# A change to a kernel

A Trainium2 kernel in raw Bass. Each change is traced through the code before it is run; then its result is given, and at the end why.

## The inputs

From the reference program:

~~~python
kernel_name = 'mk_flamingo_gated_d2_seqx_r2_8e8914'
~~~

The reference program's inputs, by name, type and shape:

~~~text
x: float32 [2, 2048, 512]
ctx_1024: float32 [2, 154, 512]
mask_Bx1xSxS2_ik1: int32 [2, 1, 2048, 154]
g_xattn: float32 [2]
g_ffn: float32 [2]
L0_xattn_wq: float32 [512, 512]
L0_xattn_wk: float32 [512, 512]
L0_xattn_wv: float32 [512, 512]
L0_xattn_wo: float32 [512, 512]
L0_xattn_bq: float32 [512]
L0_xattn_bk: float32 [512]
L0_xattn_bv: float32 [512]
L0_xattn_bo: float32 [512]
L0_ffn_gate_w: float32 [512, 64]
L0_ffn_shared_gate_w: float32 [512, 1]
L0_ffn_shared_gate_up_w: float32 [512, 2048]
L0_ffn_shared_down_w: float32 [1024, 512]
L0_ffn_expert_gate_up_w: float32 [64, 512, 512]
L0_ffn_expert_down_w: float32 [64, 256, 512]
L1_xattn_wq: float32 [512, 512]
L1_xattn_wk: float32 [512, 512]
L1_xattn_wv: float32 [512, 512]
L1_ffn_W_Q: float32 [512, 512]
L1_ffn_W_K: float32 [512, 512]
L1_ffn_W_O: float32 [512, 512]
L1_ffn_W_inv: float32 [512, 512]
L1_ffn_V_fwd: float32 [8, 512, 64]
L1_ffn_W_fwd: float32 [8, 512, 64]
L1_ffn_U_fwd: float32 [8, 512, 64]
L1_ffn_b_fwd: float32 [8, 512]
L1_ffn_V_inv: float32 [8, 512, 64]
L1_ffn_W_inv_exp: float32 [8, 512, 64]
L1_ffn_U_inv: float32 [8, 512, 64]
L1_ffn_b_inv: float32 [8, 512]
L1_ffn_router_w1: float32 [512, 512]
L1_ffn_router_b1: float32 [512]
L1_ffn_router_w2: float32 [8, 512]
L1_ffn_router_b2: float32 [8]
L1_ffn_alpha_bi: float32 []
L1_ffn_expert_bias: float32 [8]
~~~

## The kernel

This version passes the check below. Parts that the changes do not touch are left out, as marked.

~~~python
from contextlib import ExitStack
from itertools import count
import concourse.bass as bass
from concourse import mybir
F32, F16, BF16 = mybir.dt.float32, mybir.dt.float16, mybir.dt.bfloat16
U32, I32 = mybir.dt.uint32, mybir.dt.int32
ALU, ACT = mybir.AluOpType, mybir.ActivationFunctionType
AX = mybir.AxisListType
P = 128
D = 512
KT = D // P
BATCH, SEQ, CTX = 2, 2048, 154
T = BATCH * SEQ
BLK = 512
TPB = BLK // P
NBB = SEQ // BLK
NB = BATCH * NBB
HEADS, HD = 16, 32
HH = HEADS // 2
REM = CTX - P
HG = P // HD
E, TOPK, CAP = 64, 8, 256
SLOTS = E * CAP
EI = 256
IS = 1024
FB = IS // P
RH, KE, RR = 512, 8, 64
KR = KE * RR
# ... lines 29 to 32 left out
def semaphores(nc, ctx, tag, names):
    return {n: ctx.enter_context(nc.semaphore(f"{tag}_{n}")) for n in names.split()}
def stage_end(nc, s):
    nc.all_engine_barrier()
    for sem in s.values():
        nc.sync.sem_clear(sem)
    nc.all_engine_barrier()
def split3(nc, out, lhs, rhs, ks, start=True, stop=True):
    n = len(ks)
    for i, k in enumerate(ks):
        for j, (a, b) in enumerate(TERMS):
            mm = nc.tensor.matmul(out, lhs(a, k), rhs(b, k), start=start and i == 0 and j == 0,
# ... lines 45 to 51 stand in the diff
        self.x = [sb(f"x{i}", [P, TPB, D], F32) for i in range(nx)]
        self.z = [sb(f"z{i}", [P, D], F32) for i in range(2)]
        self.zs = [sb(f"zs{i}", [P, 2, D], F16) for i in range(2)]
        self.zT = [sb(f"zT{i}", [P, 2, KT, BLK], F16) for i in range(nturned)]
        self.stats = sb("stats", [P, TPB, 6], F32)
# ... lines 57 to 62 stand in the diff
        return self.zT[b % self.nturned]
    def landed(self, b):
        return self.s[f"x_in{b % self.nx}"], 16 * (b // self.nx + 1)
    def sync_load(self, b, src):
        self.nc.sync.dma_start(
            self.block(b)[:, :, :], src[b * BLK:(b + 1) * BLK, :].rearrange("(t p) d -> p t d", p=P)
        ).then_inc(self.s[f"x_in{b % self.nx}"], 16)
    def vector_stats(self, b):
        v, s, x = self.nc.vector, self.s, self.block(b)
        v.wait_ge(*self.landed(b))
        for t in range(TPB):
            st = v.bn_stats(self.stats[:, t, :], x[:, t, :])
        st.then_inc(s["stat"], 1)
        v.wait_ge(s["stat"], b + 1)
        for t in range(TPB):
            ag = v.bn_aggr(self.mv[:, t, :], self.stats[:, t, :])
        ag.then_inc(s["mv"], 1)
    def scalar_deviation(self, b):
        a, s = self.nc.scalar, self.s
        a.wait_ge(s["mv"], b + 1)
        a.activation(self.sd[:, :], self.mv[:, :, 1], ACT.Sqrt, bias=self.K.eps[:, 0:1]).then_inc(s["sd"], 1)
    def vector_rstd(self, b):
        v, s = self.nc.vector, self.s
        v.wait_ge(s["sd"], b + 1)
        v.reciprocal(self.rstd[:, :], self.sd[:, :]).then_inc(s["rstd"], 1)
    def vector_z(self, n):
        v, s = self.nc.vector, self.s
        b, t = divmod(n, TPB)
        v.wait_ge(s["rstd"], b + 1)
        if n >= 2:
            v.wait_ge(s["lo"], n - 1)
        v.tensor_scalar(self.z[n % 2][:, :], self.block(b)[:, t, :], self.mv[:, t, 0:1], self.rstd[:, t:t + 1],
                        ALU.subtract, ALU.mult).then_inc(s["z"], 1)
    def scalar_high(self, n):
        a, s = self.nc.scalar, self.s
        a.wait_ge(s["z"], n + 1)
        if n >= 2:
            a.wait_ge(s["turned"], n - 1)
        a.copy(self.zs[n % 2][:, 0, :], self.z[n % 2][:, :]).then_inc(s["hi"], 1)
    def vector_low(self, n):
        v, s = self.nc.vector, self.s
        v.wait_ge(s["hi"], n + 1)
        v.tensor_tensor(self.zs[n % 2][:, 1, :], self.z[n % 2][:, :], self.zs[n % 2][:, 0, :],
                        ALU.subtract).then_inc(s["lo"], 1)
    def halves_in(self, bank):
        return bank[:, :].bitcast(F16).rearrange("p (h k n) -> p h k n", h=2, k=KT)
    def tensor_turn(self, n, bank):
        t_, s = self.nc.tensor, self.s
        t_.wait_ge(s["lo"], n + 1)
        out = self.halves_in(bank)
        for h in range(2):
            for k in range(KT):
                mm = t_.transpose(out[:, h, k, :], self.zs[n % 2][:, h, k * P:(k + 1) * P], self.K.id16[:, :])
        mm.then_inc(s["turned"], 1)
    def turn_out(self, n):
        return self.s["odd" if n % 2 else "even"], n // 2 + 1
    def tile_out(self, n):
        return self.turned(n // TPB)[:, :, :, (n % TPB) * P:(n % TPB + 1) * P]
    def scalar_turned(self, n, bank):
        a, s = self.nc.scalar, self.s
        a.wait_ge(s["turned"], n + 1)
        a.copy(self.tile_out(n), self.halves_in(bank)).then_inc(s["even"], 1)
    def vector_turned(self, n, bank):
        v, s = self.nc.vector, self.s
        v.wait_ge(s["turned"], n + 1)
        v.tensor_copy(self.tile_out(n), self.halves_in(bank)).then_inc(s["odd"], 1)
    def tensor_block(self, b):
        self.nc.tensor.wait_ge(self.s["even"], 2 * b + 2)
        self.nc.tensor.wait_ge(self.s["odd"], 2 * b + 2)
def place(h):
    return (h % HG) * (HH // HG) + h // HG
class Consts:
    pass
def constants(nc, ctx, I):
    K = Consts()
    sb = lambda n, s, d: ctx.enter_context(nc.sbuf_tensor(n, s, d))
    K.id32, K.id16, K.eps = sb("id32", [P, P], F32), sb("id16", [P, P], F16), sb("eps", [P, 1], F32)
    K.gates, K.tg, K.tgw = sb("gates", [P, 4], F32), sb("tg", [P, 4], F32), sb("tgw", [P, 4], F32)
    K.idle = sb("idle", [P, 2], F32)
    with ExitStack() as own:
# ... lines 143 to 157 left out
        def vector():
# ... lines 159 to 162 left out
            nc.vector.tensor_scalar(K.tgw[:, :], K.tg[:, :], 1.0 / WS, None, ALU.mult)
# ... lines 164 to 166 left out
        vector()
        stage_end(nc, s)
    return K
def attention(nc, K, I, layer, src, dst):
    L0 = layer == 0
    tag = f"at{layer}"
# ... lines 173 to 193 stand in the diff
        qT = [sb(f"qT{i}", [P, KT, BLK], F32) for i in range(2)]
        sc = [sb(f"s{i}", [P, HH, CTX], F32) for i in range(NS)]
        prob = [sb(f"p{i}", [P, HH * (P + HD)], F32) for i in range(2)]
        pT = [sb(f"pT{i}", [P, HH + 2, BLK], F32) for i in range(2)]
        mx, sm, rs = ([sb(f"{n}{i}", [P, HH], F32) for i in range(3)] for n in ("mx", "sm", "rs"))
        wk_d, wv_d, wq_d = (I[f"L{layer}_xattn_{n}"].rearrange("(k p) m -> p k m", p=P) for n in ("wkT", "wvT", "wqT"))
        if L0:
# ... lines 201 to 203 left out
            bv, bo, tbo = sb("bv", [P, D], F32), sb("bo", [P, D], F32), sb("tbo", [P, D], F32)
            limi = sb("mi", [P, TPB, CTX], I32)
            lim = [sb(f"lim{i}", [P, TPB, CTX], F32) for i in range(2)]
            ctxb = (sb("ctx", [P, KT, CTX + P], F32), oT[:, :, :, :].bitcast(F32).rearrange("p h k n -> p (h k) n")
                    .rearrange("p (k a) n -> p k (a n)", a=2))
        else:
            oF = sb("oF", [P, KT, BLK], F32)
            ctxb = (oF, sb("ctx", [P, KT, CTX + P], F32))
        kctx, rctx = [c[:, :, 0:CTX] for c in ctxb], [c[:, :, CTX:CTX + P] for c in ctxb]
        def prologue():
            def sync():
                nc.sync.dma_start(qT[0][:, :, :], wq_d).then_inc(s["w_in"], 16)
                nc.sync.dma_start(wk[:, :, :], wk_d).then_inc(s["wk_in"], 16)
                nc.sync.dma_start(wv[:, :, :], wv_d).then_inc(s["wv_in"], 16)
                if L0:
                    nc.sync.dma_start(qT[1][:, :, :], I["L0_xattn_woT"].rearrange("(k p) m -> p k m", p=P)
# ... lines 220 to 224 left out
                    for to, n in ((bv, "bv"), (bo, "bo")):
                        nc.sync.dma_start(to[:, :], I[f"L0_xattn_{n}"].rearrange("(a n) -> a n", a=1)
                                          .broadcast_to([P, D])).then_inc(s["bias_in"], 16)
                nc.sync.wait_ge(s["wk_in"], 16)
                nc.sync.wait_ge(s["wv_in"], 16)
            def scalar():
                nc.scalar.wait_ge(s["w_in"], 16)
                nc.scalar.activation(wq[:, 0, :, :], qT[0][:, :, :], ACT.Copy, scale=WS).then_inc(s["w_hi"], 1)
                if L0:
                    nc.scalar.wait_ge(s["wo_in"], 16)
                    nc.scalar.activation(wo[:, 0, :, :], qT[1][:, :, :], ACT.Copy, scale=WS).then_inc(s["w_hi"], 1)
            def vector():
                v = nc.vector
                v.wait_ge(s["w_hi"], 1)
                v.scalar_tensor_tensor(wq[:, 1, :, :], qT[0][:, :, :], WS, wq[:, 0, :, :], ALU.mult, ALU.subtract)
                if L0:
                    v.wait_ge(s["w_hi"], 2)
                    v.scalar_tensor_tensor(wo[:, 1, :, :], qT[1][:, :, :], WS, wo[:, 0, :, :], ALU.mult, ALU.subtract)
                    v.wait_ge(s["bias_in"], 64)
                    v.tensor_scalar(bqs[:, :], bq[:, :], HD ** -0.5, None, ALU.mult)
                    v.tensor_scalar(tbo[:, :], bo[:, :], K.tg[:, 0:1], None, ALU.mult)
                for g in range(BATCH):
                    v.memset(VR[g][:, :, :], 0.0)
            def gpsimd():
                for buf in prob:
                    nc.gpsimd.memset(buf[:, :], 0.0)
            sync()
            scalar()
# ... lines 253 to 307 stand in the diff
                e.wait_ge(s[f"kctx_in{g}"], 16)
                for m in range(KT):
                    out = bank(("k", g, m), (s["k_out"], KT * g + m + 1))
                    for i in range(KT):
                        mm = e.matmul(out[:, 0:CTX], wk[:, i, m * P:(m + 1) * P], kctx[g][:, i, :],
                                      start=(i == 0), stop=(i == KT - 1))
                    mm.then_inc(s["k_mm"], 1)
            def piece(what, B, k):
                if what == "turn":
                    n = B * TPB + k
                    nrm.tensor_turn(n, bank(("turn", n), nrm.turn_out(n)))
                elif what == "project":
                    if k == 0:
                        nrm.tensor_block(B)
                    out = bank(("q", B, k), (s["q_out"], KT * B + k + 1))
                    split3(nc, out[:, :], lambda h, i: wq[:, h, i, k * P:(k + 1) * P],
                           lambda h, i: nrm.turned(B)[:, h, i, :], range(KT)).then_inc(s["q_mm"], 1)
                elif what == "keys":
                    keys(B)
                elif what == "value_rows":
                    if k:
                        e.wait_ge(s[f"rctx_in{B}"], 16)
                    out = bank(("v", B, k), (s["v_out"], 2 * B + k + 1))
                    for i in range(KT):
                        mm = e.matmul(out[:, :], rctx[B][:, i, :] if k else kctx[B][:, i, 0:P], wv[:, i, :],
                                      start=(i == 0), stop=(i == KT - 1))
                    mm.then_inc(s["v_mm"], 1)
                elif what == "values":
                    u, gi = k
                    n = 4 * B + 2 * u + gi
# ... lines 338 to 345 stand in the diff
                    for j in range(HG):
                        o = grp * P + j * HD
                        e.matmul(out[j * HD:(j + 1) * HD, :], V[g][:, o:o + HD], ptb[:, place(gi * HG + j), :],
                                 start=True, stop=False)
                    for j in range(HG):
                        mm = e.matmul(out[j * HD:(j + 1) * HD, :], VR[g][:, grp, j * HD:(j + 1) * HD], ptb[:, HH + gi, :],
                                      start=False, stop=True)
                    mm.then_inc(s["o_mm"], 1)
                elif what == "finish":
                    n = B * TPB + k
                    if k == 0:
                        e.wait_ge(s["o_lo" if L0 else "o_hi"], 4 * B + 4)
                    out = bank(("f", n), (s["x_out"], n + 1))
                    if L0:
                        mm = split3(nc, out[:, :], lambda h, i: oT[:, h, i, k * P:(k + 1) * P],
                                    lambda h, i: wo[:, h, i, :], range(KT))
                    else:
                        for i in range(KT):
                            mm = e.transpose(out[:, i * P:(i + 1) * P], oF[:, i, k * P:(k + 1) * P], K.id32[:, :])
                    mm.then_inc(s["f_mm"], 1)
            keys(0)
            for what in plan[-1]:
                piece(*what)
            for n in range(STEPS):
                if n < UNITS:
                    i = n
                    B, u, t = i // UPB, i // TPB % 2, i % TPB
                    if i % (NBB * UPB) == 0:
# ... lines 374 to 393 stand in the diff
            scale = HD ** -0.5 / WS
            def piece(what, B, k):
                n = B * TPB + k if what in ("prepare", "turn") else 0
                if what == "stats":
                    nrm.scalar_deviation(B)
                elif what == "prepare":
                    nrm.scalar_high(n)
                elif what == "turn" and n % 2 == 0:
                    if B:
                        e.wait_ge(s["q_mm"], KT * B)
                    nrm.scalar_turned(n, bank_of["turn", n])
                elif what == "project":
                    e.wait_ge(s["q_mm"], KT * B + k + 1)
                    if k == 0 and B >= 2:
                        e.wait_ge(s["s_mm"], UPB * (B - 1))
                    src_ = bank_of["q", B, k]
                    if L0:
                        q = e.activation(qT[B % 2][:, k, :], src_[:, :], ACT.Identity, bias=bqs[:, k:k + 1], scale=scale)
                    else:
                        q = e.activation(qT[B % 2][:, k, :], src_[:, :], ACT.Copy, scale=scale)
                    q.then_inc(s["q_out"], 1)
                elif what == "values":
                    u, gi = k
                    n = 4 * B + 2 * u + gi
                    if (u, gi) == (0, 0) and B:
                        e.wait_ge(s["f_mm"], TPB * B)
                    if n == 0:
                        e.wait_ge(s["v_mm"], 2 * BATCH)
# ... lines 422 to 451 stand in the diff
            e = nc.vector
            own, step = s["own"], own_steps
            def piece(what, B, k):
                n = B * TPB + k if what in ("prepare", "low", "turn", "finish") else 0
                if what == "stats":
                    nrm.vector_stats(B)
                    nrm.vector_rstd(B)
                elif what == "prepare":
                    nrm.vector_z(n)
                elif what == "low":
                    nrm.vector_low(n)
                elif what == "turn" and n % 2:
                    if B:
                        e.wait_ge(s["q_mm"], KT * B)
                    nrm.vector_turned(n, bank_of["turn", n])
                elif what == "limits":
                    l = lim[B % 2]
                    e.wait_ge(s["mask_in"], 16 * (B + 1))
                    if B >= 2:
                        e.wait_ge(s["clip"], UPB * (B - 1))
                    e.tensor_scalar(l[:, :, :], limi[:, :, :], 0.0, None, ALU.not_equal).then_inc(s["lim_got"], 1)
                    e.wait_ge(s["lim_got"], B + 1)
                    e.tensor_scalar(l[:, :, :], l[:, :, :], 1e30, -1e30, ALU.mult, ALU.add).then_inc(own, 1)
                    e.wait_ge(own, next(step))
                    e.tensor_scalar(l[:, :, :], l[:, :, :], 100.0, None, ALU.add).then_inc(own, 1)
                    e.wait_ge(own, next(step))
                elif what == "keys":
                    keys(B)
                elif what == "value_rows":
                    e.wait_ge(s["v_mm"], 2 * B + k + 1)
                    rows_ = bank_of["v", B, k]
                    if k == 0:
                        if L0:
                            e.tensor_tensor(V[B][:, :], rows_[:, :], bv[:, :], ALU.add).then_inc(s["v_out"], 1)
                        else:
                            e.tensor_copy(V[B][:, :], rows_[:, :]).then_inc(s["v_out"], 1)
                    else:
                        for h in range(HG):
                            rows = slice(HD * h, HD * h + HD)
# ... lines 491 to 497 left out
                        out.then_inc(s["v_out"], 1)
                elif what == "values" and L0:
                    u, gi = k
# ... lines 501 to 506 left out
                elif what == "finish":
# ... lines 508 to 511 left out
                    e.scalar_tensor_tensor(x[:, k, :], bank_of["f", n][:, :],
                                           K.tgw[:, 0:1] if L0 else K.tg[:, 1:2], x[:, k, :],
                                           ALU.mult, ALU.add).then_inc(s["x_out"], 1)
            def keys(g):
                for m in range(KT):
                    e.wait_ge(s["k_mm"], KT * g + m + 1)
                    src_ = bank_of["k", g, m]
                    if L0:
                        o = e.tensor_scalar(KTn[g][:, m, :], src_[:, 0:CTX], bk[:, m:m + 1], None, ALU.add)
                    else:
                        o = e.tensor_copy(KTn[g][:, m, :], src_[:, 0:CTX])
                    o.then_inc(s["k_out"], 1)
            keys(0)
# ... lines 525 to 542 stand in the diff
                        e.scalar_tensor_tensor(sc[i % NS][:, :, :], S[:, :, 0:CTX], -100.0,
# ... lines 544 to 569 stand in the diff
                    e.tensor_tensor(x[:, k, :], x[:, k, :], tbo[:, :], ALU.add).then_inc(s["x_bias"], 1)
            for what in plan[-1]:
                piece(*what)
            for n in range(STEPS):
                if 0 <= n - lag - 1 < UNITS:
                    i = n - lag - 1
                    pb, sb_, rb = prob[i % 2], sc[i % NS], rs[i % 3]
                    if i >= 2:
                        e.wait_ge(s["p_mm"], 3 * (i - 2) + 3)
                    e.wait_ge(s["rsum"], i + 1)
                    main = pb[:, 0:HH * P].rearrange("p (h n) -> p h n", h=HH)
                    rem = pb[:, HH * P:].rearrange("p (j r n) -> p r j n", r=HG, n=HD)
                    srem = sb_[:, :, P:CTX].rearrange("p (r j) n -> p r j n", r=HG)
                    rrem = rb[:, :].rearrange("p (r j) -> p r j", r=HG)[:, :, :, None]
                    e.tensor_tensor(main, sb_[:, :, 0:P], rb[:, :, None].broadcast_to([P, HH, P]), ALU.mult)
                    e.tensor_tensor(rem[:, :, :, 0:REM], srem, rrem.broadcast_to([P, HG, HH // HG, REM]), ALU.mult
                                    ).then_inc(s["prob"], 1)
                for what in plan[n]:
                    piece(*what)
        def sync():
            e = nc.sync
            def piece(what, B, k):
# ... lines 592 to 597 stand in the diff
                            e.wait_ge(s["lim_got"], B)
                        e.dma_start(limi[:, :, :], I["mask"][B * BLK:(B + 1) * BLK, :]
                                    .rearrange("(t p) n -> p t n", p=P)).then_inc(s["mask_in"], 16)
                elif what == "finish" and k == TPB - 1:
                    e.wait_ge(s["x_out"], TPB * B + TPB)
                    e.dma_start(dst[B * BLK:(B + 1) * BLK, :].rearrange("(t p) d -> p t d", p=P),
                                nrm.block(B)[:, :, :]).then_inc(s[f"st{B % NX}"], 16)
            for g in range(BATCH):
                e.dma_start(kctx[g], I["ctxT"][g, :, :].rearrange("(k p) n -> p k n", p=P)).then_inc(s[f"kctx_in{g}"], 16)
                e.dma_start(rctx[g], I["ctxR"][g, :, :].rearrange("(k p) n -> p k n", p=P)).then_inc(s[f"rctx_in{g}"], 16)
            piece("load", 0, 0)
            for what in plan[-1]:
                piece(*what)
            for n in range(STEPS):
# ... lines 612 to 618 stand in the diff
        scalar()
        vector()
        gpsimd()
        sync()
        stage_end(nc, s)
def shared_and_route(nc, K, I, src, dst, zrows, ids, outer):
    NX = 3
    with ExitStack() as ctx:
        sb = lambda n, s_, d: ctx.enter_context(nc.sbuf_tensor(f"sh_{n}", s_, d))
        ps = lambda n, s_: ctx.enter_context(nc.psum_tensor(f"sh_{n}", s_, F32))
        s = semaphores(nc, ctx, "sh", Norm.SEMS + " st0 st1 st2 zst0 zst1 cleared ids_in w_in0 w_in1 w_in2 w_hi w_lo tri iota own"
                       " lg_mm lg_sub ex_out sg_out chosen pos_mm pos_far pos_set route gu_mm silu a ahi alo f_mm x_out")
        scat = [outer.enter_context(nc.semaphore(f"sh_scat{i}")) for i in range(2)]
        gen = [ps(f"g{i}", [P, 512]) for i in range(3)]
        gu = [ps(f"gu{i}", [P, 2, 512]) for i in range(2)]
        LG = ps("LG", [P, TPB, E + 1])
        nrm = Norm(nc, ctx, "sh", s, K, nx=NX)
# ... lines 636 to 648 left out
        M = sb("M", [P, TPB, E], BF16)
        top, idx, idxf = sb("top", [P, TPB, TOPK], F32), sb("idx", [P, TPB, TOPK], U32), sb("idxf", [P, TPB, TOPK], F32)
        mx, sm, rs = sb("mx", [P, TPB], F32), sb("sm", [P, TPB], F32), sb("rs", [P, TPB], F32)
# ... lines 652 to 664 left out
        def prologue():
            def sync():
                for n, (src_, _) in enumerate(pieces):
                    if n >= NX:
                        nc.sync.wait_ge(s["w_lo"], n - NX + 1)
                    nc.sync.dma_start(staged[n], src_).then_inc(s[f"w_in{n % NX}"], 16)
# ... lines 671 to 673 left out
            def scalar():
                for n, (_, half) in enumerate(pieces):
                    nc.scalar.wait_ge(s[f"w_in{n % NX}"], 16 * (n // NX + 1))
                    nc.scalar.activation(half(0), staged[n], ACT.Copy, scale=WS).then_inc(s["w_hi"], 1)
            def vector():
                v = nc.vector
                for n, (_, half) in enumerate(pieces):
                    v.wait_ge(s["w_hi"], n + 1)
# ... lines 682 to 692 left out
                v.wait_ge(s["own"], next(own_steps))
# ... lines 694 to 708 left out
        bank_of = {}
        def tensor():
            e = nc.tensor
            free = [None] * 3
            turns = count()
            def bank(key, freed):
                i = next(turns) % 3
                if free[i]:
                    e.wait_ge(*free[i])
                bank_of[key], free[i] = gen[i], freed
                return gen[i]
            def turn(n):
                nrm.tensor_turn(n, bank(("turn", n), nrm.turn_out(n)))
            def logits(b):
# ... lines 723 to 726 left out
                for t in range(TPB):
                    mm = split3(nc, LG[:, t, :], lambda h, k: nrm.turned(b)[:, h, k, t * P:(t + 1) * P],
                                lambda h, k: wgt[:, h, k, :], range(KT))
                mm.then_inc(s["lg_mm"], 1)
            def positions(b):
# ... lines 732 to 736 left out
                for t in range(TPB):
# ... lines 738 to 740 left out
                    mm = e.matmul(pos[:, t, :], tri[:, :], M[:, t, :], start=False, stop=True)
                mm.then_inc(s["pos_mm"], 1)
# ... lines 743 to 745 left out
            for b in range(NB):
                for f in range(FB):
# ... lines 748 to 751 left out
                    for j in range(2):
                        o = j * IS + f * P
                        mm = split3(nc, gu[k % 2][:, j, :], lambda h, i: wgu[:, h, i, o:o + P],
                                    lambda h, i: nrm.turned(b)[:, h, i, :], range(KT))
                    mm.then_inc(s["gu_mm"], 1)
# ... lines 757 to 769 left out
        def scalar():
# ... lines 771 to 775 left out
            def turned(n):
# ... lines 777 to 781 left out
            def choose(b):
                e.wait_ge(s["lg_sub"], b + 1)
                e.activation(ex[:, :, :], ex[:, :, :], ACT.Exp, scale=1.0 / WS).then_inc(s["ex_out"], 1)
                e.activation(sg[:, :], LG[:, :, E], ACT.Exp, scale=-1.0 / WS).then_inc(s["sg_out"], 1)
# ... lines 786 to 790 left out
            for b in range(NB):
                nxt = b + 1 < NB
                for f in range(FB):
# ... lines 794 to 801 left out
                    e.copy(actT[:, 0, f, :], act32[k % 2][:, :]).then_inc(s["ahi"], 1)
# ... lines 803 to 810 left out
        def vector():
            e = nc.vector
            own = s["own"]
            def turned(n):
# ... lines 815 to 819 left out
            def choose(b):
# ... lines 821 to 823 left out
                e.tensor_reduce(mx[:, :], LG[:, :, 0:E], AX.X, ALU.max).then_inc(own, 1)
                e.wait_ge(own, next(own_steps))
# ... lines 826 to 831 left out
                e.wait_ge(own, next(own_steps))
# ... lines 833 to 836 left out
                e.wait_ge(own, next(own_steps))
                e.tensor_reduce(sm[:, :], top[:, :, :], AX.X, ALU.add).then_inc(own, 1)
                e.tensor_scalar(M[:, :, :], rep[:, :, :], 0.0, None, ALU.is_lt).then_inc(s["chosen"], 1)
                e.tensor_scalar(idxf[:, :, :], idx[:, :, :], float(CAP), None, ALU.mult)
                e.wait_ge(own, next(own_steps))
                e.reciprocal(rs[:, :], sm[:, :]).then_inc(own, 1)
                e.wait_ge(own, next(own_steps))
# ... lines 844 to 846 left out
                e.wait_ge(own, next(own_steps))
                e.reciprocal(sg[:, :], sg[:, :]).then_inc(own, 1)
                e.wait_ge(own, next(own_steps))
                e.tensor_scalar(sg[:, :], sg[:, :], K.tgw[:, 2:3], None, ALU.mult).then_inc(own, 1)
                e.wait_ge(own, next(own_steps))
            def positions(b):
# ... lines 853 to 855 left out
                e.tensor_scalar(far[:, :, :], pos, float(CAP), BIG, ALU.is_ge, ALU.mult).then_inc(s["pos_far"], 1)
                e.wait_ge(s["pos_far"], b + 1)
                e.tensor_tensor(slot[:, :, :], slot[:, :, :], far[:, :, :], ALU.max)
                e.tensor_reduce(sum4[:, :], M[:, :, :].rearrange("p t e -> p e t"), AX.X, ALU.add).then_inc(own, 1)
                e.wait_ge(own, next(own_steps))
                e.tensor_tensor(tally[:, :], tally[:, :], sum4[:, :], ALU.add).then_inc(own, 1)
                e.wait_ge(own, next(own_steps))
                e.tensor_copy(tallyb[:, :], tally[:, :]).then_inc(s["pos_set"], 1)
                shape = [P, TPB, TOPK, E]
                e.tensor_tensor(eq[:, :, :, :], iexp[:, None, None, :].broadcast_to(shape),
                                idxf[:, :, :, None].broadcast_to(shape), ALU.is_equal).then_inc(own, 1)
                e.wait_ge(own, next(own_steps))
                e.tensor_tensor(eq[:, :, :, :], eq[:, :, :, :], slot[:, :, None, :].broadcast_to(shape), ALU.mult
                                ).then_inc(own, 1)
                e.wait_ge(own, next(own_steps))
                e.tensor_reduce(slotk[:, :, :], eq[:, :, :, :], AX.X, ALU.add).then_inc(own, 1)
# ... lines 872 to 961 left out
def experts(nc, K, I, zrows, ids, dst, outer):
    NS = CAP // P
    EK = EI // P
    AHEAD = 4
    NG = NS * AHEAD
    with ExitStack() as ctx:
        sb = lambda n, s_, d: ctx.enter_context(nc.sbuf_tensor(f"ex_{n}", s_, d))
        ps = lambda n, s_: ctx.enter_context(nc.psum_tensor(f"ex_{n}", s_, F32))
# ... lines 970 to 976 left out
        rows = sb("rows", [P, P, 2], F32)
        to, idxu, wt = sb("to", [P, E * NS], U32), sb("idxu", [P, E * NS], U32), sb("wt", [P, E * NS], F32)
        st1 = [sb(f"w1_{i}", [P, KT, 2 * EI], F32) for i in range(3)]
        st2 = [sb(f"w2_{i}", [P, EK, D], F32) for i in range(3)]
# ... lines 981 to 988 left out
        def tensor():
            e = nc.tensor
            def turn(x):
                for t in range(NS):
# ... lines 993 to 997 left out
                    for h in range(2):
                        for k in range(KT):
                            mm = e.transpose(out[:, h, k, :], xg[n % NG][:, h, k, :], K.id16[:, :])
                    mm.then_inc(s["x_mm"], 1)
            def up(x):
# ... lines 1003 to 1008 left out
                for f in range(2 * EK):
                    mm = split3(nc, gu[x % 2][:, f // EK, (f % EK) * CAP:(f % EK + 1) * CAP],
# ... lines 1011 to 1032 left out
        def scalar():
# ... lines 1034 to 1045 left out
            def turned(x):
# ... lines 1047 to 1078 left out
        def vector():
# ... lines 1080 to 1088 left out
            def turned(x):
# ... lines 1090 to 1164 left out
def fused_experts(nc, K, I, src, dst):
    PS = 1.0 / 64.0
    NX = 3
    NJ = 2 * KR // P
    QD = 32
    WR = 3 * QD
    with ExitStack() as ctx:
        sb = lambda n, s_, d: ctx.enter_context(nc.sbuf_tensor(f"fe_{n}", s_, d))
        ps = lambda n, s_: ctx.enter_context(nc.psum_tensor(f"fe_{n}", s_, F32))
# ... lines 1174 to 1176 left out
        gen = [ps(f"g{i}", [P, 512]) for i in range(2)]
        trio = [ps(f"p{i}", [P, 3, 512]) for i in range(2)]
        nrm = Norm(nc, ctx, "fe", s, K, nx=NX)
        left, right = ([sb(f"{n}{i}", [P, 2, KT, KR], F16) for i in range(2)] for n in ("lf", "rt"))
# ... lines 1181 to 1196 left out
        mx, sm, rs = (sb(n, [P, TPB, 2], F32) for n in ("mx", "sm", "rs"))
# ... lines 1198 to 1200 left out
        wq, wk, inv, inv_q, inv_k = *nrm.zT, czs[1], prodT[:, :, 0:KT, :], prodT[:, :, KT:NJ, :]
# ... lines 1202 to 1216 left out
        bank_of = {}
        def tensor():
            e = nc.tensor
            free = [None, None]
            turns = count()
            def bank(key, freed):
                i = next(turns) % 2
                if free[i]:
                    e.wait_ge(*free[i])
                bank_of[key], free[i] = gen[i], freed
                return gen[i]
            def turn(n):
                nrm.tensor_turn(n, bank(("turn", n), nrm.turn_out(n)))
# ... lines 1230 to 1247 left out
            def logits(b):
                out = bank(("r", b), (s["r_out"], b + 1))
                e.wait_ge(s["h_out"], 2 * KT * (b + 1))
                for i in range(2):
                    for k in range(KT):
                        mm = e.matmul(out[QD * k:QD * k + QD, :], r2w[:, i, k, :], h32[i][:, k, :],
                                      start=(i == 0), stop=(i == 1))
                mm.then_inc(s["r_mm"], 1)
            def folded(b):
                out = bank(("lg", b), (s["lg"], b + 1))
                e.wait_ge(s["r_out"], b + 1)
                for t in range(TPB):
                    mm = e.matmul(out[:, 2 * KE * t:2 * KE * (t + 1)], rT[:, t * P:(t + 1) * P], fold[:, :],
                                  start=True, stop=True)
                mm.then_inc(s["lg_mm"], 1)
            def weights(b):
                out = bank(("wt", b), (s["wt_lo"], b + 1))
                e.wait_ge(s["wr"], b + 1)
                for t in range(TPB):
                    mm = e.transpose(out[0:WR, t * P:(t + 1) * P], wr[:, t, :], K.id32[:, :])
# ... lines 1268 to 1329 left out
        def scalar():
# ... lines 1331 to 1337 left out
            def turned(n):
# ... lines 1339 to 1425 left out
        def vector():
# ... lines 1427 to 1454 left out
                e.tensor_scalar(nf[:, :], nf[:, :], K.tgw[:, 3:4], 1.0 / PS, ALU.mult, ALU.mult).then_inc(s["ready"], 1)
            def turned(n):
# ... lines 1457 to 1635 left out
def program(nc, I, out):
# ... lines 1637 to 1639 left out
    with ExitStack() as ctx:
        K = constants(nc, ctx, I)
# ... lines 1642 to 1679 left out
    I = {n: nc.dram_tensor(n, v.shape, mybir.dt.from_np(v.dtype), kind="ExternalInput").ap()
         for n, v in arrays.items()}
# ... lines 1682 to 1685 left out
~~~

## The check

Each version is built for the chip and then run in the instruction-level simulator with its race detector on. The run must end, and the outputs must be finite and agree with the reference within bounds. A version can fail by a data race, a semaphore race, a deadlock, NaN or inf, wrong values, a read of memory that it has not written, or a refusal by the build. The simulator fills memory that was never written with NaN and refuses most reads of bytes that still belong to an earlier tile.

## Change 1, to the kernel above

~~~diff
--- before.py
+++ after.py
@@ -45,7 +45,7 @@
                                   stop=stop and i == n - 1 and j == 2)
     return mm
 class Norm:
-    SEMS = "x_in0 x_in1 x_in2 x_in3 stat mv sd rstd z hi lo turned even odd"
+    SEMS = "x_in0 x_in1 x_in2 x_in3 x_in4 stat mv sd rstd z hi lo turned even odd"
     def __init__(self, nc, ctx, tag, s, K, nx=3, nturned=2):
         sb = lambda n, shape, d: ctx.enter_context(nc.sbuf_tensor(f"{tag}_{n}", shape, d))
         self.nc, self.s, self.K, self.nx, self.nturned = nc, s, K, nx, nturned
@@ -57,6 +57,9 @@
         self.mv = sb("mv", [P, TPB, 2], F32)
         self.sd = sb("sd", [P, TPB], F32)
         self.rstd = sb("rstd", [P, TPB], F32)
+    def ring(self, x):
+        self.x.append(x)
+        self.nx += 1
     def block(self, b):
         return self.x[b % self.nx]
     def turned(self, b):
@@ -173,21 +176,21 @@
     UPB = 2 * TPB
     UNITS = NB * UPB
     lag = 1 if L0 else 0
-    STEPS = UNITS + 9
-    NX = 4
+    STEPS = UNITS + UPB + lag
+    NX = 5
     NS = 3 if L0 else 2
     with ExitStack() as ctx:
         sb = lambda n, s_, d: ctx.enter_context(nc.sbuf_tensor(f"{tag}_{n}", s_, d))
         ps = lambda n, s_: ctx.enter_context(nc.psum_tensor(f"{tag}_{n}", s_, F32))
         s = semaphores(nc, ctx, tag, Norm.SEMS + " w_in wk_in wv_in wo_in bias_in mask_in kctx_in0 kctx_in1 rctx_in0 rctx_in1"
-                       " st0 st1 st2 st3 w_hi own k_mm k_out v_mm v_out q_mm q_out s_mm clip neg expd rsum prob"
+                       " st0 st1 st2 st3 st4 w_hi own k_mm k_out v_mm v_out q_mm q_out s_mm clip neg expd rsum prob"
                        " p_mm p_act p_vec o_mm o_hi o_lo f_mm x_out x_bias lim_got")
-        gen = [ps(f"g{i}", [P, 512]) for i in range(2)]
-        trp = [ps(f"t{i}", [P, 512]) for i in range(2)]
+        gen = [ps(f"g{i}", [P, 512]) for i in range(4)]
         S = ps("S", [P, HH, 256])
-        nrm = Norm(nc, ctx, tag, s, K, nx=NX, nturned=1)
+        nrm = Norm(nc, ctx, tag, s, K, nx=NX - 1, nturned=1)
         wq = sb("wq", [P, 2, KT, D], F16)
         wk, wv = sb("wk", [P, KT, D], F32), sb("wv", [P, KT, D], F32)
+        nrm.ring(wk)
         KTn = [sb(f"KT{g}", [P, KT, CTX], F32) for g in range(BATCH)]
         V = [sb(f"V{g}", [P, D], F32) for g in range(BATCH)]
         VR = [sb(f"VR{g}", [P, KT, P], F32) for g in range(BATCH)]
@@ -253,55 +256,64 @@
             vector()
             gpsimd()
             nc.all_engine_barrier()
+        TURNS = ((-10, -10, -9, -9), (-7, -6, -5, -4) if L0 else (-8, -7, -4, -3))
+        VALS, FIN = ((7, 8, 11, 12), (13, 13, 14, 14)) if L0 else ((6, 7, 10, 11), (12, 12, 13, 13))
         plan = {n: [] for n in range(-1, STEPS)}
         for b in range(NB):
             n = b * UPB
             at = lambda m, *what: plan[max(m, -1)].append(what)
+            turns, proj = TURNS if b != 1 else ((-8, -8, -7, -7), (-6, -5, -4, -3))
             if b == 0:
                 at(1, "value_rows", 0, 0)
                 at(2, "value_rows", 0, 1)
                 at(3, "keys", 1, 0)
                 at(4, "value_rows", 1, 0)
                 at(5, "value_rows", 1, 1)
-            else:
-                at(n - 13, "load", b, 0)
+            if b:
+                at(n + (-10 if b == 1 else turns[0]) - 9, "load", b, 0)
             if L0:
                 at(n - 7, "limits", b, 0)
-            ready = n - 7
-            at(ready - 4, "stats", b, 0)
-            for t in range(0, TPB, 2):
-                for lead, what in ((-3, "prepare"), (-2, "low"), (-2, "turn")):
-                    for t_ in (t, t + 1):
-                        at(ready + lead + t // 2, what, b, t_)
+            at(n + turns[0] - 2, "stats", b, 0)
+            for t in range(TPB):
+                for lead, what in ((-1, "prepare"), (0, "low"), (0, "turn")):
+                    at(n + turns[t] + lead, what, b, t)
+                if L0:
+                    at(n + t, "bias", b, t)
             for m in range(KT):
-                at(n + (-7, -7, -6, -6)[m], "project", b, m)
+                at(n + proj[m], "project", b, m)
             for u in range(2):
                 for gi in range(2):
-                    at(n + TPB * (u + 1) + 2 + lag + gi * (1 if L0 else 2), "values", b, (u, gi))
+                    at(n + VALS[2 * u + gi], "values", b, (u, gi))
             for t in range(TPB):
-                at(n + UPB + (5 + t // 2 if L0 else 5), "finish", b, t)
+                at(n + FIN[t], "finish", b, t)
         rank = dict(low=0, turn=2, prepare=3)
         for n in range(STEPS):
             plan[n].sort(key=lambda what: rank.get(what[0], 1))
         bank_of = {}
+        by_scalar = 2 if L0 else 1
+        def left(i, part):
+            if part < by_scalar:
+                return s["p_act"], by_scalar * i + part + 1
+            return s["p_vec"], (3 - by_scalar) * i + part - by_scalar + 1
+        def part_out(i, part):
+            n = HG if part < 2 else 2
+            return (pT[i // TPB % 2][:, HG * part:HG * part + n, i % TPB * P:(i % TPB + 1) * P],
+                    bank_of["p", i, part][:, 0:n * P].rearrange("p (j n) -> p j n", j=n))
         def tensor():
             e = nc.tensor
-            free = [None, None]
+            free = [None] * len(gen)
             turns = count()
             def bank(key, freed):
-                i = next(turns) % 2
+                i = next(turns) % len(gen)
                 if free[i]:
                     e.wait_ge(*free[i])
                 bank_of[key], free[i] = gen[i], freed
                 return gen[i]
             def keys_turned(i, j0, part):
-                k = 3 * i + part
-                if k >= 2:
-                    j, was = divmod(k - 2, 3)
-                    e.wait_ge(*((s["p_vec"], j + 1) if was == 2 else (s["p_act"], 2 * j + was + 1)))
+                out = bank(("p", i, part), left(i, part))
                 n = min(4, HH + 2 - j0)
                 for j in range(n):
-                    mm = e.transpose(trp[k % 2][:, j * P:(j + 1) * P],
+                    mm = e.transpose(out[:, j * P:(j + 1) * P],
                                      prob[i % 2][:, (j0 + j) * P:(j0 + j + 1) * P], K.id32[:, :])
                 mm.then_inc(s["p_mm"], 1)
             def keys(g):
@@ -338,8 +350,8 @@
                     unit = UPB * B + TPB * u + TPB
                     g = B // NBB
                     e.wait_ge(s["v_out"], 2 * g + 2)
-                    e.wait_ge(s["p_act"], 2 * unit)
-                    e.wait_ge(s["p_vec"], unit)
+                    e.wait_ge(s["p_act"], by_scalar * unit)
+                    e.wait_ge(s["p_vec"], (3 - by_scalar) * unit)
                     out = bank(("o", n), (s["o_lo" if L0 else "o_hi"], n + 1))
                     ptb = pT[(2 * B + u) % 2]
                     grp = 2 * u + gi
@@ -374,20 +386,23 @@
                         e.wait_ge(s["k_out"], KT * (B // NBB) + KT)
                     e.wait_ge(s["q_out"], KT * B + 2 * u + 2)
                     if i:
-                        e.wait_ge(s["clip" if L0 else "expd"], i)
+                        e.wait_ge(*((s["clip"], i) if L0 else (s["expd"], 2 * i)))
                     for h in range(HH):
-                        o, m = HD * (h % HG), 2 * u + h // HG
-                        mm = e.matmul(S[:, place(h), 0:CTX], qT[B % 2][o:o + HD, m, t * P:(t + 1) * P],
-                                      KTn[B // NBB][o:o + HD, m, :], start=True, stop=True)
+                        rows, m = slice(HD * (h % HG), HD * (h % HG) + HD), 2 * u + h // HG
+                        mm = e.matmul(S[:, place(h), 0:CTX], qT[B % 2][rows, m, t * P:(t + 1) * P],
+                                      KTn[B // NBB][rows, m, :], start=True, stop=True)
                     mm.then_inc(s["s_mm"], 1)
                 i = n - lag - 2
-                if 0 <= n - lag - 2 < UNITS:
+                if 0 <= i < UNITS:
                     e.wait_ge(s["prob"], i + 1)
                     keys_turned(i, 0, 0)
+                for what in plan[n][:1]:
+                    piece(*what)
+                if 0 <= i < UNITS:
                     keys_turned(i, 4, 1)
-                for what in plan[n]:
+                for what in plan[n][1:]:
                     piece(*what)
-                if 0 <= n - lag - 2 < UNITS:
+                if 0 <= i < UNITS:
                     keys_turned(i, HH, 2)
         def scalar():
             e = nc.scalar
@@ -422,30 +437,36 @@
                     e.wait_ge(s["o_mm"], n + 1)
                     to = oT[:, 0, 2 * u + gi, :] if L0 else oF[:, 2 * u + gi, :]
                     e.copy(to, bank_of["o", n][:, :]).then_inc(s["o_hi"], 1)
+            def exps(i, part):
+                if not 0 <= i < UNITS:
+                    return
+                e.wait_ge(s["neg"], 2 * i + part + 1)
+                if not L0 and i >= NS:
+                    e.wait_ge(s["prob"], i - NS + 1)
+                if i >= 3:
+                    e.wait_ge(s["rsum"], i - 2)
+                for h in range(HG):
+                    k = HG * part + h
+                    x = e.activation(sc[i % NS][:, k, :], sc[i % NS][:, k, :] if L0 else S[:, k, 0:CTX], ACT.Exp,
+                                     bias=mx[i % 3][:, k:k + 1], accum_out=sm[i % 3][:, k:k + 1])
+                x.then_inc(s["expd"], 1)
+            def part_copy(i, part):
+                if not 0 <= i < UNITS:
+                    return
+                if part == 0 and i % TPB == 0 and i // TPB >= 2:
+                    e.wait_ge(s["o_mm"], 2 * (i // TPB) - 2)
+                e.wait_ge(s["p_mm"], 3 * i + part + 1)
+                e.copy(*part_out(i, part)).then_inc(s["p_act"], 1)
             for what in plan[-1]:
                 piece(*what)
             for n in range(STEPS):
-                i = n - lag - 2
-                if 0 <= n - lag - 2 < UNITS:
-                    ptb = pT[i // TPB % 2]
-                    if i % TPB == 0 and i // TPB >= 2:
-                        e.wait_ge(s["o_mm"], 2 * (i // TPB) - 2)
-                    for part in range(2):
-                        e.wait_ge(s["p_mm"], 3 * i + part + 1)
-                        e.copy(ptb[:, 4 * part:4 * part + 4, i % TPB * P:(i % TPB + 1) * P],
-                               trp[(3 * i + part) % 2][:, :].rearrange("p (j n) -> p j n", j=4)
-                               ).then_inc(s["p_act"], 1)
-                if 0 <= n - lag < UNITS:
-                    i = n - lag
-                    e.wait_ge(s["neg"], i + 1)
-                    if not L0 and i >= NS:
-                        e.wait_ge(s["prob"], i - NS + 1)
-                    if i >= 3:
-                        e.wait_ge(s["rsum"], i - 2)
-                    for h in range(HH):
-                        x = e.activation(sc[i % NS][:, h, :], sc[i % NS][:, h, :] if L0 else S[:, h, 0:CTX], ACT.Exp,
-                                         bias=mx[i % 3][:, h:h + 1], accum_out=sm[i % 3][:, h:h + 1])
-                    x.then_inc(s["expd"], 1)
+                for part in range(2):
+                    if L0:
+                        exps(n - lag, part)
+                    if part < by_scalar:
+                        part_copy(n - lag - 2, part)
+                    if not L0:
+                        exps(n - lag, part)
                 for what in plan[n]:
                     piece(*what)
         def vector():
@@ -525,18 +546,12 @@
             for what in plan[-1]:
                 piece(*what)
             for n in range(STEPS):
-                if 0 <= n - lag - 1 < UNITS:
-                    i = n - lag - 1
-                    e.wait_ge(s["expd"], i + 1)
-                    if i >= 3:
-                        e.wait_ge(s["prob"], i - 2)
-                    e.reciprocal(rs[i % 3][:, :], sm[i % 3][:, :]).then_inc(s["rsum"], 1)
+                i = n
                 if n < UNITS:
-                    i = n
                     B, t = i // UPB, i % TPB
                     e.wait_ge(s["s_mm"], i + 1)
                     if i >= 3:
-                        e.wait_ge(s["expd"], i - 2)
+                        e.wait_ge(s["expd"], 2 * (i - 2))
                     if L0:
                         if i >= NS:
                             e.wait_ge(s["prob"], i - NS + 1)
@@ -544,26 +559,29 @@
                                                lim[B % 2][:, t:t + 1, :].broadcast_to([P, HH, CTX]),
                                                ALU.max, ALU.min).then_inc(s["clip"], 1)
                         e.wait_ge(s["clip"], i + 1)
-                        top = e.tensor_reduce(mx[i % 3][:, :], sc[i % NS][:, :, :], AX.X, ALU.max)
-                    else:
-                        top = e.tensor_reduce(mx[i % 3][:, :], S[:, :, 0:CTX], AX.X, ALU.max)
-                    top.then_inc(own, 1)
-                    e.wait_ge(own, next(step))
-                    e.tensor_scalar(mx[i % 3][:, :], mx[i % 3][:, :], -1.0, None, ALU.mult).then_inc(s["neg"], 1)
-                for what in plan[n]:
-                    piece(*what)
-                if 0 <= n - lag - 2 < UNITS:
-                    i = n - lag - 2
-                    if i % TPB == 0 and i // TPB >= 2:
-                        e.wait_ge(s["o_mm"], 2 * (i // TPB) - 2)
-                    e.wait_ge(s["p_mm"], 3 * i + 3)
-                    e.tensor_copy(pT[i // TPB % 2][:, HH:HH + 2, i % TPB * P:(i % TPB + 1) * P],
-                                  trp[(3 * i + 2) % 2][:, 0:2 * P].rearrange("p (j n) -> p j n", j=2)
-                                  ).then_inc(s["p_vec"], 1)
+                    for part in range(2):
+                        half = slice(HG * part, HG * part + HG)
+                        e.tensor_reduce(mx[i % 3][:, half], sc[i % NS][:, half, :] if L0 else S[:, half, 0:CTX], AX.X, ALU.max,
+                                        negate=True).then_inc(s["neg"], 1)
+                j = n - lag - 1
+                if 0 <= j < UNITS:
+                    e.wait_ge(s["expd"], 2 * j + 2)
+                    if j >= 3:
+                        e.wait_ge(s["prob"], j - 2)
+                    e.reciprocal(rs[j % 3][:, :], sm[j % 3][:, :]).then_inc(s["rsum"], 1)
+                i = n - lag - 2
+                for part in range(by_scalar, 3):
+                    for what in plan[n][:1] if part < 2 else plan[n][2 - by_scalar:]:
+                        piece(*what)
+                    if 0 <= i < UNITS:
+                        if i % TPB == 0 and i // TPB >= 2:
+                            e.wait_ge(s["o_mm"], 2 * (i // TPB) - 2)
+                        e.wait_ge(s["p_mm"], 3 * i + part + 1)
+                        e.tensor_copy(*part_out(i, part)).then_inc(s["p_vec"], 1)
         def gpsimd():
             e = nc.gpsimd
             def piece(what, B, k):
-                if what == "prepare" and L0:
+                if what == "bias":
                     n = B * TPB + k
                     x = nrm.block(B)
                     e.wait_ge(s["z"], n + 1)
@@ -592,6 +610,8 @@
                 if what == "load":
                     if B >= NX:
                         e.wait_ge(s[f"st{B % NX}"], 16 * (B // NX))
+                    elif B == NX - 1:
+                        e.wait_ge(s["k_mm"], KT * BATCH)
                     nrm.sync_load(B, src)
                     if L0:
                         if B:
@@ -612,7 +632,7 @@
                 for what in plan[n]:
                     piece(*what)
             for i in range(NX):
-                e.wait_ge(s[f"st{i}"], 16 * (NB // NX))
+                e.wait_ge(s[f"st{i}"], 16 * len(range(i, NB, NX)))
         prologue()
         own_steps = count(1)
         tensor()
~~~

### Trace

1. Hunks in order.
   - `Norm.SEMS` gains `x_in4`; `ring` appends to `x` and raises `nx`.
   - `STEPS = UNITS + UPB + lag`, `NX = 5`, sem `st4`; `trp` goes and `gen` has 4 banks; `nrm.ring(wk)`.
   - Plan tables `TURNS`, `VALS`, `FIN`; a separate `bias` piece; `left`, `part_out`, `by_scalar`.
   - Tensor: one ring for everything, transposes interleaved with plan pieces, `expd` waits doubled.
   - Scalar: `exps` per half, `part_copy`.
   - Vector: two negated half reduces, reciprocal after them, copies of parts `by_scalar`..2.
   - GpSimd: `bias`. Sync: `k_mm` wait for block 4, new final store counts.

2. Space. PSUM: `gen` is 4 banks, `S` is 8*256*4 = 8192 bytes, 4 banks; the total is 8, as before. SBUF: `Norm` still allocates 4 `x` tiles, and `wk` [P,4,512] F32 has the shape of `x`. Nothing grows. Attention semaphores: 14 + 10 + 5 + 14 + 10 = 53, under the 256 on the core, of which some are reserved.

3. Does block 4 overwrite `wk` while it is read? `4 % 5 = 4` selects `wk`. Its only printed readers are the `keys` matmuls, with 4 `k_mm` increments per batch; `elif B == NX - 1: e.wait_ge(s["k_mm"], KT * BATCH)` is 8, all of them. The initial DMA into `wk` is waited by sync before the prologue barrier. `landed(4)` is `x_in4` at 16. Closed. Loads 5, 6, 7 wait for st0, st1, st2 at 16, the stores of blocks 0, 1, 2. Final counts: `len(range(i,8,5))` is 2,2,2,1,1, matching the stores.

4. Plan range. `TURNS` is a pair whose second element is the conditional: turns (-10,-10,-9,-9), proj by layer. L0: the last finish is 56+14 = 70, STEPS 73; the last transpose of unit 63 is at 66. L1: last finish 69, STEPS 72. No key is missing.

5. Single `zT`: does turn(b) overwrite what project(b-1) reads? Turns sit at 8b-10..-9; project b-1 ends at 8b-12 (L0) or 8b-11 (L1). For b=1 turns are at 0,1 after project 0 at -1; for b=2 turns start at 6, project 1 ends at 5. Both copiers wait `q_mm >= KT*B`, so the data order holds and no cycle forms.

6. Norm scratch. stats(1) is in plan[-1] after every block 0 `low`; `low` waits `hi`, which waits `z`, so the reads of `mv` are complete. Block 1 z tiles are at -1,-1,0,0 and stats(2) at 4; stats(b) is at 8b-12, the previous z tiles end at 8b-18. `prepare` of a later pair ranks after `turn`, and its `turned`/`lo` waits refer to tiles two earlier. This holds.

7. Ring release counts. L0: parts 0,1 give `p_act` 2i+1, 2i+2; part 2 gives `p_vec` i+1. L1: part 0 gives `p_act` i+1; parts 1,2 give `p_vec` 2i+1, 2i+2. The copies increment in that order. `values` waits `by_scalar*unit` and `(3-by_scalar)*unit`: for B=0,u=0, L0 8 and 4, L1 4 and 8, exactly four units. The counts agree.

8. Can the ring deadlock? Each allocation waits for the fourth before it. L0 step 3 allocates p0(0), k0..k3, then project, with p1 after keys: k3 waits for p0, copied by scalar after `exps(2,0)`, whose `neg` came in vector step 2; p1 waits for k0, freed by vector `keys(1)`, which runs after reciprocal(1) needing `expd` 4 from scalar step 2. No cycle. L1 step 3: vector runs `plan[n][:1]` = keys before its part 1 copy, the same order as tensor.

9. Busy steps. L0 step 14: p0, p1, f2, f3, t0, t1, p2; t0 waits p0, t1 waits p1 (both scalar, before its plan), p2 waits f2, freed by vector before its p2 copy. L1 step 12: p0, f0, p1, f1, project, p2; project waits p0, p2 waits f0. Vector `stats` then needs scalar's Sqrt, behind the project copy, which needs only that matmul. L1 step 14: t1 waits p0, p2 waits p1, which vector copies right after its first `low`. All advance.

10. Softmax buffers. `expd` is now 2 per unit. Vector rewrites `mx[i%3]` after `expd >= 2*(i-2)`, both halves of unit i-3. `exps` waits `rsum >= i-2` before `sm[i%3]`, and `neg >= 2*i+part+1` for its own half. Reciprocal waits `2*j+2`. L1 tensor waits `expd >= 2*i` before rewriting `S`; those activations followed both `neg` increments, so vector's reads are finished. For i=3: mx needs 2, S needs 6; both are reached. `sc` reuse keeps its `prob` waits: L0 3 slots, L1 2 slots.

11. PSUM bank sharing in L1: scalar exps on slots 0..3 of `S` touch S banks 0,1 while vector's second reduce reads banks 2,3. Scalar takes banks 2,3 only after `neg` 2i+2, the end of that reduce. The row tiles of the score matmuls go to bank h%4 by `place(h)`, one bank per row group. There is no conflict. L0 exps on `sc` halves are disjoint from vector's other half.

12. `negate=True` on a max reduce replaces the reduce and multiply by -1. The Trainium skill does not state the builder's argument; read by its name it gives -max, the required bias. Removed `own` increments left together with their `next(step)` waits, so the remaining `limits` pairs stay aligned.

13. `pT` reuse. Group w waits `o_mm >= 2w-2`. L0 w=2 copies at step 11, values of group 0 at 7,8; L1 step 10 against 6,7. For L1 vector tests it in both parts; L0 scalar tests it at part 0, before part 1 in queue order. `oT`/`oF`: values(B) come at 8B+7 or 8B+6, finish(B-1) ends at 8B+6 or 8B+5, and `f_mm` is waited. The first write over context memory waits `v_mm` 4, whose last matmul (step 5) follows keys(1).

14. Sync in L0. Load 2 in plan[-1] holds sync at `lim_got` 2, given at vector step 1, which needs mask 1 already issued. Load 4 (step 13) holds it until limits 3 at step 17; store 0 follows, and load 5 at 21 waits for it; stats 5 is at 28. No cycle. `bias` waits `z`, and GpSimd reaches it at 8b+t, ahead of finish at 8b+13; the finish wait on `x_bias` lies in lines left out.

15. Weighing: no fault is found. The riskiest new access is block 4's DMA into `wk`, closed by `e.wait_ge(s["k_mm"], KT * BATCH)`; next is the shared four-bank ring, whose release counts and order match. What remains is the negated reduce and the unseen lines. The forecast is that this version should pass.

Verdict before the run: it passes the check (chance of passing: 84 in 100).

### Result

The version passed the check.

## Why change 1 passed

A near version failed with a data race:

~~~text
PsumBankConflict: PSUM bank conflict (core 0): DVE READ(at0_S) and the earlier PE WRITE(at0_S) both use PSUM bank 4, partitions 0-31, and nothing orders them: the earlier instruction is PE instruction #101 and engine DVE is only synchronized with PE instructions through #100.
Prior Instruction I-245 :  PE Matmult out=[dt.float32@at0_S_set+154:[[2048, 128], [1, 154]]] in=[dt.float32@at0_KT0_set+154:[[616, 32], [1, 154]], dt.float32@at0_qT0_set+512:[[2048, 32], [1, 128]]] start_tensor_calc=True stop_tensor_calc=True tile_size=(32, 128) tile_position=(0, 0) 
[cut]
~~~

From that version to this one (the hunks that bear on the fault; 5 others are left out):

~~~diff
--- before.py
+++ after.py
@@ -177,5 +179,4 @@
     STEPS = UNITS + UPB + lag
     NX = 5
-    NQ = 3
     NS = 3 if L0 else 2
     with ExitStack() as ctx:
@@ -186,5 +187,5 @@
                        " p_mm p_act p_vec o_mm o_hi o_lo f_mm x_out x_bias lim_got")
         gen = [ps(f"g{i}", [P, 512]) for i in range(4)]
-        S = ps("S", [P, HG, 512])
+        S = ps("S", [P, HH, 256])
         nrm = Norm(nc, ctx, tag, s, K, nx=NX - 1, nturned=1)
         wq = sb("wq", [P, 2, KT, D], F16)
@@ -212,5 +213,4 @@
             oF = sb("oF", [P, KT, BLK], F32)
             ctxb = (oF, sb("ctx", [P, KT, CTX + P], F32))
-        quad = lambda q: S[:, :, q % NQ * CTX:(q % NQ + 1) * CTX]
         kctx, rctx = [c[:, :, 0:CTX] for c in ctxb], [c[:, :, CTX:CTX + P] for c in ctxb]
         def prologue():
@@ -386,13 +386,11 @@
                         e.wait_ge(s["k_out"], KT * (B // NBB) + KT)
                     e.wait_ge(s["q_out"], KT * B + 2 * u + 2)
-                    for q in (2 * i, 2 * i + 1):
-                        if q >= NQ:
-                            e.wait_ge(s["clip" if L0 else "expd"], q - NQ + 1)
-                        m = 2 * u + q % 2
-                        for h in range(HG):
-                            rows = slice(HD * h, HD * h + HD)
-                            mm = e.matmul(quad(q)[:, h, :], qT[B % 2][rows, m, t * P:(t + 1) * P],
-                                          KTn[B // NBB][rows, m, :], start=True, stop=True)
-                        mm.then_inc(s["s_mm"], 1)
+                    if i:
+                        e.wait_ge(*((s["clip"], i) if L0 else (s["expd"], 2 * i)))
+                    for h in range(HH):
+                        rows, m = slice(HD * (h % HG), HD * (h % HG) + HD), 2 * u + h // HG
+                        mm = e.matmul(S[:, place(h), 0:CTX], qT[B % 2][rows, m, t * P:(t + 1) * P],
+                                      KTn[B // NBB][rows, m, :], start=True, stop=True)
+                    mm.then_inc(s["s_mm"], 1)
                 i = n - lag - 2
                 if 0 <= i < UNITS:
@@ -440,27 +438,34 @@
                     to = oT[:, 0, 2 * u + gi, :] if L0 else oF[:, 2 * u + gi, :]
                     e.copy(to, bank_of["o", n][:, :]).then_inc(s["o_hi"], 1)
+            def exps(i, part):
+                if not 0 <= i < UNITS:
+                    return
+                e.wait_ge(s["neg"], 2 * i + part + 1)
+                if not L0 and i >= NS:
+                    e.wait_ge(s["prob"], i - NS + 1)
+                if i >= 3:
+                    e.wait_ge(s["rsum"], i - 2)
+                for h in range(HG):
+                    k = HG * part + h
+                    x = e.activation(sc[i % NS][:, k, :], sc[i % NS][:, k, :] if L0 else S[:, k, 0:CTX], ACT.Exp,
+                                     bias=mx[i % 3][:, k:k + 1], accum_out=sm[i % 3][:, k:k + 1])
+                x.then_inc(s["expd"], 1)
+            def part_copy(i, part):
+                if not 0 <= i < UNITS:
+                    return
+                if part == 0 and i % TPB == 0 and i // TPB >= 2:
+                    e.wait_ge(s["o_mm"], 2 * (i // TPB) - 2)
+                e.wait_ge(s["p_mm"], 3 * i + part + 1)
+                e.copy(*part_out(i, part)).then_inc(s["p_act"], 1)
             for what in plan[-1]:
                 piece(*what)
             for n in range(STEPS):
                 for part in range(2):
-                    i = n - lag
-                    if 0 <= i < UNITS:
-                        q = 2 * i + part
-                        e.wait_ge(s["neg"], q + 1)
-                        if not L0 and i >= NS:
-                            e.wait_ge(s["prob"], i - NS + 1)
-                        if i >= 3:
-                            e.wait_ge(s["rsum"], i - 2)
-                        for h in range(HG):
-                            k = HG * part + h
-                            x = e.activation(sc[i % NS][:, k, :], sc[i % NS][:, k, :] if L0 else quad(q)[:, h, :], ACT.Exp,
-                                             bias=mx[i % 3][:, k:k + 1], accum_out=sm[i % 3][:, k:k + 1])
-                        x.then_inc(s["expd"], 1)
-                    i = n - lag - 2
-                    if 0 <= i < UNITS and part < by_scalar:
-                        if part == 0 and i % TPB == 0 and i // TPB >= 2:
-                            e.wait_ge(s["o_mm"], 2 * (i // TPB) - 2)
-                        e.wait_ge(s["p_mm"], 3 * i + part + 1)
-                        e.copy(*part_out(i, part)).then_inc(s["p_act"], 1)
+                    if L0:
+                        exps(n - lag, part)
+                    if part < by_scalar:
+                        part_copy(n - lag - 2, part)
+                    if not L0:
+                        exps(n - lag, part)
                 for what in plan[n]:
                     piece(*what)
@@ -543,32 +548,30 @@
             for n in range(STEPS):
                 i = n
-                for part in range(2):
-                    if n < UNITS:
-                        B, t = i // UPB, i % TPB
-                        q = 2 * i + part
-                        heads = slice(HG * part, HG * part + HG)
-                        e.wait_ge(s["s_mm"], q + 1)
-                        if i >= 3:
-                            e.wait_ge(s["expd"], 2 * (i - 2))
-                        if L0:
-                            if i >= NS:
-                                e.wait_ge(s["prob"], i - NS + 1)
-                            e.scalar_tensor_tensor(sc[i % NS][:, heads, :], quad(q), -100.0,
-                                                   lim[B % 2][:, t:t + 1, :].broadcast_to([P, HG, CTX]),
-                                                   ALU.max, ALU.min).then_inc(s["clip"], 1)
-                            e.wait_ge(s["clip"], q + 1)
-                        e.tensor_reduce(mx[i % 3][:, heads], sc[i % NS][:, heads, :] if L0 else quad(q), AX.X, ALU.max,
+                if n < UNITS:
+                    B, t = i // UPB, i % TPB
+                    e.wait_ge(s["s_mm"], i + 1)
+                    if i >= 3:
+                        e.wait_ge(s["expd"], 2 * (i - 2))
+                    if L0:
+                        if i >= NS:
+                            e.wait_ge(s["prob"], i - NS + 1)
+                        e.scalar_tensor_tensor(sc[i % NS][:, :, :], S[:, :, 0:CTX], -100.0,
+                                               lim[B % 2][:, t:t + 1, :].broadcast_to([P, HH, CTX]),
+                                               ALU.max, ALU.min).then_inc(s["clip"], 1)
+                        e.wait_ge(s["clip"], i + 1)
+                    for part in range(2):
+                        half = slice(HG * part, HG * part + HG)
+                        e.tensor_reduce(mx[i % 3][:, half], sc[i % NS][:, half, :] if L0 else S[:, half, 0:CTX], AX.X, ALU.max,
                                         negate=True).then_inc(s["neg"], 1)
-                    j = n - lag - 1
-                    if part == 0 and 0 <= j < UNITS:
-                        e.wait_ge(s["expd"], 2 * j + 2)
-                        if j >= 3:
-                            e.wait_ge(s["prob"], j - 2)
-                        e.reciprocal(rs[j % 3][:, :], sm[j % 3][:, :]).then_inc(s["rsum"], 1)
+                j = n - lag - 1
+                if 0 <= j < UNITS:
+                    e.wait_ge(s["expd"], 2 * j + 2)
+                    if j >= 3:
+                        e.wait_ge(s["prob"], j - 2)
+                    e.reciprocal(rs[j % 3][:, :], sm[j % 3][:, :]).then_inc(s["rsum"], 1)
                 i = n - lag - 2
                 for part in range(by_scalar, 3):
-                    if part == 2:
-                        for what in plan[n]:
-                            piece(*what)
+                    for what in plan[n][:1] if part < 2 else plan[n][2 - by_scalar:]:
+                        piece(*what)
                     if 0 <= i < UNITS:
                         if i % TPB == 0 and i // TPB >= 2:
~~~

`S` is the place that could break: PE writes the next scores into PSUM banks that DVE has just read, or is still reading.

In the near version `quad` placed three quads side by side in the same four banks, and `if q >= NQ:` let quads 0, 1 and 2 be written with no wait for a release of `S`. DVE waited for `s_mm` 1 and read quad 0. The message's PE #101 writes `at0_S_set+154`, the columns of quad 1, in bank 4, while DVE is synchronized only through #100, likely the last matmul of quad 0. The columns differ and the bank is the same. The message and the PSUM page of the Trainium skill agree on the rule: order accesses by bank and quadrant, not by address.

Here all eight heads of a unit are written before one `s_mm` increment, and DVE waits for `i + 1`. PE then waits for `(s["clip"], i) if L0 else (s["expd"], 2 * i)` before the next unit. In L0, `clip` comes from the instruction that reads `S`. In L1, a unit's second `expd` increment follows both of its `neg` increments, and the count 2 * i includes it, so the reduces are done too. L1's first exp half reads two banks of `S` and the second reduce the other two. On a chip: not run.

The trace in hindsight. The forecast was right. Steps 10 and 11 decided it for L1: `expd` 2i before `S` is rewritten, and disjoint banks for the two halves. The same guard in L0, the `clip` wait, was never traced, and that is the layer where the near version failed. Step 2 is false in "14 + 10 + 5 + 14 + 10 = 53": `Norm.SEMS` now has 15 names, so the total is 54. Step 10 is loose in "those activations followed both `neg` increments": the first half's activations wait only for `neg` 2i+1, and it is the second half's that wait for 2i+2; the conclusion stands. Step 12 guessed the meaning of `negate=True`; the pass settles that the build takes it and that the values agree. Step 14 left the finish wait on `x_bias` to left-out lines; the run found no race or deadlock there.

To carry over. When a change splits a PSUM tile into parts released separately, check per bank and quadrant that no engine writes one part while another engine reads its neighbour, even at disjoint columns.
